# A change to a kernel

A Trainium2 kernel in raw Bass. Each change is traced through the code before it is run; then its result is given, and at the end why.

## The inputs

From the reference program:

~~~python
kernel_name = 'mk_gnn_preln_d2_gnn_r32_e39a25'
~~~

The reference program's inputs, by name, type and shape:

~~~text
x: float32 [3125, 128]
src: int32 [103125]
dst: int32 [103125]
edge_attr_64: float32 [103125, 64]
L0_gnn_W1: float32 [128, 256]
L0_gnn_a_src1: float32 [256]
L0_gnn_a_dst1: float32 [256]
L0_gnn_b1: float32 [256]
L0_gnn_W2: float32 [256, 128]
L0_gnn_a_src2: float32 [128]
L0_gnn_a_dst2: float32 [128]
L0_gnn_b2: float32 [128]
L1_gnn_W: float32 [128, 128]
L1_gnn_att_src: float32 [128]
L1_gnn_att_dst: float32 [128]
L1_gnn_bias: float32 [128]
L1_gnn_We: float32 [64, 128]
L1_gnn_be: float32 [128]
~~~

## The kernel

This version passes the check below. Parts that the changes do not touch are left out, as marked.

~~~python
from collections import namedtuple
from contextlib import ExitStack
import concourse.bass as bass
from concourse import mybir
def gat_stack_kernel(nc, x, edges, apart, W1, a_src1, a_dst1, b1, W2, a_src2, a_dst2, b2,
                     W3, a_src3, a_dst3, b3, out):
    fp32, bf16 = mybir.dt.float32, mybir.dt.bfloat16
    i32, u8, fp8 = mybir.dt.int32, mybir.dt.uint8, mybir.dt.float8e3
    ALU, ACT, AX = mybir.AluOpType, mybir.ActivationFunctionType, mybir.AxisListType
    MAX_OVER_PARTITIONS = bass.bass_isa.ReduceOp.max
    N, D = x.shape
    E = edges.shape[0]
# ... lines 13 to 15 left out
    T = N // P
# ... lines 17 to 33 left out
    RING = 8
# ... lines 35 to 48 left out
    JT = len(SPLIT) - 1
    NT = NC * JT
# ... lines 51 to 60 left out
    with ctx:
# ... lines 62 to 167 left out
        ring = [scratch[0:P, 2 * OH + i * CD:2 * OH + (i + 1) * CD] for i in range(RING)]
        ring.append(gathered[:, :, :].rearrange("p g e -> p (g e)").bitcast(fp32)[:, 1500:1500 + CD])
        slot = [ring[s % RING if s < T - 1 else RING] for s in range(T)]
# ... lines 171 to 175 left out
        raw_at = 2 * OH + RING * CD
# ... lines 177 to 189 left out
        ps = ctx.enter_context(nc.psum_tensor("ps", [128, 8 * 512], fp32))
# ... lines 191 to 214 left out
        def place(t, j):
            return LAST_AT if j and t == NT - 1 else HALF[j][2]
# ... lines 217 to 256 left out
        gen_out = sem("gen_out")
        gen_over = sem("gen_over")
        gen_plane = sem("gen_plane")
        gen_stored = sem("gen_stored")
        counts_done = sem("counts_done")
        g0_ready = sem("g0_ready")
        g0_T = sem("g0_T")
        g0_sb = sem("g0_sb")
        ab0_ps = sem("ab0_ps")
        ab_ready = sem("ab_ready")
        h_ones = sem("h_ones")
        ext_lin = sem("ext_lin")
        ext_ready = sem("ext_ready")
        ext_out = sem("ext_out")
        ext_in = sem("ext_in")
        extg_ready = sem("extg_ready")
        scal_lin = sem("scal_lin")
        sig_ready = sem("sig_ready")
        unit_ready = sem("unit_ready")
        cut_ready = sem("cut_ready")
        back_low = sem("back_low")
        all_ready = sem("all_ready")
        within_lin = sem("within_lin")
        mode_ready = sem("mode_ready")
        b2_added = sem("b2_added")
        b3_added = sem("b3_added")
        exps_ready = sem("exps_ready")
        g_done = sem("g_done")
        rneg_ready = sem("rneg_ready")
        ga_loaded = sem("ga_loaded")
        lines_stored = sem("lines_stored")
        acc_half = sem("acc_half")
        raw_half = sem("raw_half")
        back_ready = sem("back_ready")
        kappa_ready = sem("kappa_ready")
        y_scaled = sem("y_scaled")
        prod_done = sem("prod_done")
        over_done = sem("over_done")
        rowmax_ok = sem("rowmax_ok")
        first_max = sem("first_max")
        pool_done = sem("pool_done")
        uv_ready = sem("uv_ready")
        e_ready = sem("e_ready")
        mx_done = sem("mx_done")
        p_ready = sem("p_ready")
        h_copied = sem("h_copied")
        back_lin = sem("back_lin")
        careful_g0 = sem("careful_g0")
        careful_b2 = sem("careful_b2")
        careful_lin = sem("careful_lin")
        careful_ext = sem("careful_ext")
        careful_extg = sem("careful_extg")
        careful_scal = sem("careful_scal")
        kappa_one = sem("kappa_one")
        arrived = sem("arrived")
        x_again = sem("x_again")
        y_ready = sem("y_ready")
        careful_y = sem("careful_y")
        out_done = sem("out_done")
        rest_in = sem("rest_in")
        rest_e = sem("rest_e")
        rest_mx = sem("rest_mx")
        rest_p = sem("rest_p")
        rest_pe = sem("rest_pe")
        Steps = namedtuple("Steps", "top_done top_T top_max m_lin rows_ready pe_done raw_ready raw_used z_lin rz_ready "
                                    "x_ready ln_lin ln_stats ln_pool ln_ready g_ready feat_T feat_sb h1_ps h1_half "
                                    "h1_rest h1_sb new_ps new_sb res_lin")
        F = Steps(*(sem(name) for name in Steps._fields))
        K = Steps(*(sem("careful_" + name) for name in Steps._fields))
        N_WEIGHTS, N_CONSTS, KEY_STEPS = 15, 8, 9
        LAYERS = 3
        Q = LAYERS * NC
        AHEAD = 5
        PASS_AHEAD = 6
        EARLY_TILES = 15
        LATE = 20
        FEATS = tuple((t, min(t + 4, T)) for t in range(0, T, 4))
        OWN = ((), (15, 17, 19, 21, 23), (1, 4, 6, 8, 10, 12, 14, 16, 18, 20, 22), (1, 4, 7, 10, 13, 16, 18, 20, 22))
        KEYS_TILE = 4
        FEAT_AT = tuple(KEYS_TILE + 2 + r for r in range(len(FEATS)))
# ... lines 337 to 350 stand in the diff
        TURN_MORE = (20, 22)
        At = namedtuple("At", "tops chain kappa z stats pool pe act rest_pe rest_act")
        CAREFUL = (At(1, (3, 4, 5, 6), 6, (8, 9, 10), None, (14,), (12, 15, 21), (14, 17, 23), 18, 20),
                   At(1, (3, 4, 5, 6), 6, (8, 9, 10), (13, 14), (14, 19), (18, None, 21), (16, 20, 23), None, None),
                   At(1, (3, 4, 5, 6), 6, (8, 9, 10), None, (14, 17, 20), (None,) * 3, (None,) * 3, None, None))
        FIRST_LAYER = (None,
                       At(14, (15, 15, 16, 16), 16, (17, 17, 18), None, (23,), (21, 23, 27), (23, 25, 29), 25, 27),
                       At(10, (11, 11, 12, 12), 12, (13, 13, 14), None, (20,), (17, 20, 25), (19, 22, 27), 22, 24),
                       At(4, (5, 5, 6, 6), 6, (7, 7, 8), None, (16,), (13, 16, 22), (15, 18, 24), 19, 21))
        USUAL = (At(1, (3, 4, 5, 6), 6, (8, 9, 10), None, (14,), (12, 15, 21), (14, 17, 23), 18, 20),
                 At(1, (2, 2, 3, 3), 4, (4, 4, 4), (9, 9), (11, 15), (15, None, 17), (14, 16, 19), None, None),
                 At(1, (3, 4, 5, 6), 6, (8, 9, 10), None, (14, 17, 20), (None,) * 3, (None,) * 3, None, None))
        BEFORE_LAST = (At(1, (3, 4, 5, 6), 6, (8, 9, 10), None, (14,), (12, 14, 19), (13, 16, 21), 17, 18),
                       At(1, (2, 2, 3, 3), 4, (4, 4, 4), (9, 9), (11, 15), (15, None, 17), (14, 16, 19), None, None))
        TURN = (At(None, (1, 1, 2, 2), 3, (3, 3, 3), None, (11,), (7, 9, 13), (9, 12, 15), 11, 13),
                At(None, (1, 1, 2, 2), 3, (3, 3, 3), (8, 8), (11, 15), (13, None, 15), (13, 14, 16), None, None))
        EXPS = {(0, 0): 1, (1, 0): 2, (1, EARLY_TILES): 3, (1, LATE): 4, (2, 0): 5, (2, EARLY_TILES): 6, (2, LATE): 7}
        EXT_NO = (1, 2, 4)
        LINES = {(0, 0): 1, (1, 0): 2, (1, EARLY_TILES): 3, (2, 0): 4, (2, EARLY_TILES): 5}
        HALVES = ((0, 3), (3, CT))
        def turn(q):
            return q and q % NC == 0
        def spread_tops(q, k0, k1, s0, s1):
            return tuple((s0 + (k - k0) * (s1 - s0) // (k1 - k0), q, k) for k in range(k0, k1))
        AFTER = T
        FIRST_TOPS = (None,
                      spread_tops(0, AHEAD, T, 0, 13) + spread_tops(1, 0, 10, 14, 25) + spread_tops(1, 10, 14, AFTER, AFTER),
                      spread_tops(1, 14, T, 0, 10) + spread_tops(2, 0, 17, 10, 25) + spread_tops(2, 17, 21, AFTER, AFTER),
                      spread_tops(2, 21, T, 0, 4) + spread_tops(3, 0, T, 4, 24) + spread_tops(4, 0, AHEAD, AFTER, AFTER))
        def pool_tiles(q):
            if q < len(OWN):
                return tuple(s for s in range(T) if s not in OWN[q])
            if q < NC:
                return ODD
            if turn(q):
                return tuple(sorted(ODD + TURN_MORE))
            return tuple(sorted(ODD + MORE[(1 if q < 2 * NC else 0):]))
        POOL_OF = tuple(pool_tiles(q) for q in range(Q))
        FIRST_OWN = {q: {min(s for s in range(t, T) if s not in POOL_OF[q]): t for t in (0, EARLY_TILES, LATE)}
                     for q in range(NC, Q, NC)}
        def post_at(q):
            L = (q - 1) // NC
            if q < len(FIRST_LAYER):
                return FIRST_LAYER[q]
            return TURN[L] if turn(q) else BEFORE_LAST[L] if q % NC == NC - 1 and L < 2 else USUAL[L]
        def in_odd(k, q=None):
            if q in (1, 2):
                return k % 2 == 1 and not any(at_ == AFTER and (c, k) == (q, k_) for at_, c, k_ in FIRST_TOPS[q])
            return k >= AHEAD and k % 2 == 1
        LAST_ODD = max(k for k in range(T) if in_odd(k))
        def tops_before_rows(q):
            if q in (2, 3):
                c, k = min((c, k) for at_, c, k in FIRST_TOPS[q - 1] if at_ == AFTER)
                return c * (T + 1) + k
            return q * (T + 1) if q > 1 else 0
        def top_at(q, k):
            if turn(q) and k >= LATE:
                return (21, 21, 22, 22, 23)[k - LATE]
            return (k - AHEAD) * (T - 3) // (T - 1 - AHEAD)
        def join_at(q):
            return top_at(q, T - 1) if turn(q) else top_at(q, T - 1) + 1
        def rows_at(q):
            return 23 if turn(q) else 22
# ... lines 414 to 420 stand in the diff
            return pool_no(q, s) - act_no(q, s)
        def prod_no(q, s):
            return q * T + s - pool_no(q, s)
        def pass_at(q, s):
            if turn(q) and s >= LATE:
                return q * T + 20 + (s - LATE) // 2
            if q and turn(q - 1) and s < PASS_AHEAD:
                return q * T + max(s - PASS_AHEAD, LATE + 2 - T)
            return q * T + s - PASS_AHEAD
        def slot_free(n):
            s = n % T
            return n - RING if s < RING else n - (RING - 1) if s < T - 1 else n - (T - 1)
        block = ctx.enter_context(nc.Block())
        @block.sync
        def _(sp):
            sp.dma_start(sample_i[:, :], apart[0, :, :]).then_inc(edges_in, 16)
            sp.dma_start(w1[:, :], W1).then_inc(weights_in, 16)
            sp.dma_start(w2[:, :, 0:D], W2.rearrange("(k p) f -> p k f", p=128)).then_inc(weights_in, 16)
            sp.dma_start(w3[:, 0:D], W3).then_inc(weights_in, 16)
            for k in range(KH):
                sp.dma_start(b1c[:, k:k + 1], b1[128 * k:128 * (k + 1)].unsqueeze(1)).then_inc(weights_in, 16)
            for i, a in enumerate((a_src1, a_dst1)):
                for k in range(KH):
                    sp.dma_start(av1[:, k, i:i + 1], a[128 * k:128 * (k + 1)].unsqueeze(1)).then_inc(weights_in, 16)
            for v, pair in ((av2, (a_src2, a_dst2)), (av3, (a_src3, a_dst3))):
                for i, a in enumerate(pair):
                    sp.dma_start(v[:, i:i + 1], a.unsqueeze(1)).then_inc(weights_in, 16)
            sp.dma_start(b2r[:, :], b2.unsqueeze(0).broadcast_to([P, D])).then_inc(weights_in, 16)
            sp.dma_start(b3r[:, :], b3.unsqueeze(0).broadcast_to([P, D])).then_inc(weights_in, 16)
            sp.wait_ge(first_in, 16)
            sp.dma_start(xr[:, :, :], x_v).then_inc(x_in, 16)
            sp.wait_ge(gather_in, 16 * (WG - 1))
            sp.wait_ge(x_in, 16)
            sp.dma_start(edge_sb[:, :, :], edges.rearrange("(p k) c -> p k c", p=P)).then_inc(edges_in, 16)
            sp.wait_ge(edges_in, 32)
            def store(c):
                sp.wait_ge(y_ready, c + 1)
                sp.dma_start(out_v[:, c * CT:(c + 1) * CT, :], xr[:, c * CT:(c + 1) * CT, :]).then_inc(out_done, 16)
            def write_lines(L, t0, t1):
                sp.wait_ge(g_done, LINES[L, t0])
                sp.dma_start(g_d[L, t0 * P:t1 * P].rearrange("(t p) -> p t", p=P), g_row[L % 2][:, t0:t1],
                             allow_slow_non_contiguous=True).then_inc(lines_stored, 16)
            def ga_load(q):
                L, c = q // NC, q % NC
                sp.wait_ge(lines_stored, 16 * LINES[L, 0 if L == 0 or c < EARLY_TILES // CT else EARLY_TILES])
                if q > 1:
                    sp.wait_ge(over_done, act_no(q - 1, 0))
                    sp.wait_ge(first_max, max_no(q - 1, 0))
                if q:
                    sp.wait_ge(ga_loaded, 16 * q)
                sp.dma_start(ga[q % 2], g_d[L, c * CD:(c + 1) * CD].unsqueeze(0).broadcast_to([P, CD])
                             ).then_inc(ga_loaded, 16)
            def write_extremes(e):
                sp.wait_ge(ext_ready, e + 1)
                sp.dma_start(ext_d[e, :].rearrange("(p i) -> p i", i=2), ext[:, :]).then_inc(ext_out, 16)
            def spread_extremes(e):
                sp.wait_ge(ext_out, 16 * (e + 1))
                sp.dma_start(ext_rows, ext_d[e, :].unsqueeze(0).broadcast_to([P, 2 * P])).then_inc(ext_in, 16)
            def chunk(q):
                L, c = q // NC, q % NC
                for s in range(T):
                    if s == 0 and q and q < Q - 1 and c < NC - 1:
                        ga_load(q + 1)
                    if c == NC - 1 and L < LAYERS - 1:
                        if s == 1:
                            write_extremes(2 * L + 1)
                        if s == 3:
                            spread_extremes(2 * L + 1)
                        if s == 9:
                            write_lines(L + 1, 0, EARLY_TILES)
                        if s == 16:
                            ga_load(q + 1)
                    if turn(q):
                        if s == LATE:
                            write_extremes(2 * L)
                        if s == T - 1:
                            spread_extremes(2 * L)
                    if L and c == 1 and s == 1:
                        write_lines(L, EARLY_TILES, T)
                    if L == LAYERS - 1 and c and s == 22:
# ... lines 501 to 541 left out
        def _(pool):
# ... lines 543 to 649 left out
            def first_maximum(q, s):
# ... lines 651 to 653 left out
                if n >= RING and n != T - 1:
# ... lines 655 to 768 left out
        def _(dve):
# ... lines 770 to 925 left out
            for t in range(KEYS_TILE + 1, NT - 1):
# ... lines 927 to 1014 left out
            def product(q, s):
                L, c, n = q // NC, q % NC, q * T + s
                if n >= RING and n != T - 1:
# ... lines 1018 to 1115 left out
            one_hots(NT - 1, 0)
            one_hots(NT - 1, 1)
            dve.wait_ge(half_out[1], NT)
# ... lines 1119 to 1271 left out
        def _(act):
# ... lines 1273 to 1348 left out
                act.wait_ge(S.ln_ready, c + 2)
                act.wait_ge(S.feat_T, NC + c)
                for t in range(CT):
                    last = a_.activation(gn[:, t, :], xr[:, c * CT + t, :], ACT.Relu, bias=nbias[:, t:t + 1],
                                         scale=rstd[:, t:t + 1])
                last.then_inc(S.g_ready, 1)
            def after_sums(S, q, at_, s):
                L, c = q // NC, q % NC
                if s == at_.act[0]:
                    if L == 1:
                        normalise(S, c)
                    if L == 0:
                        copy_featT(S, q)
                if s == at_.act[1]:
                    if L == 0:
                        hidden(S, c)
                    if L == 1:
                        copy_featT(S, q)
                if L == 0 and s == at_.rest_act:
                    hidden_rest(S, c)
                if s == at_.act[2]:
                    new_features(S, q)
            def move_sums(q, halves):
                if q:
                    act.wait_ge(F.raw_used, q)
                if halves:
                    act.wait_ge(acc_half, q + 1)
                else:
                    act.wait_ge(F.pe_done, (q + 1) * T)
                a_.activation(raw[:, 0:3, :], acc3[0], ACT.Copy).then_inc(raw_half, 1)
                if halves:
                    act.wait_ge(F.pe_done, (q + 1) * T)
                a_.activation(raw[:, 3:CT, :], acc3[1], ACT.Copy).then_inc(F.raw_ready, 1)
            def factors(q):
                c = q % NC
                act.wait_ge(back_ready, q + 1)
                a_.activation(kappa[:, c * CT:(c + 1) * CT], back[:, :], ACT.Exp).then_inc(kappa_ready, 1)
            def row_maximum(q, s):
                L, c, n, A = q // NC, q % NC, q * T + s, slot[s]
                k = act_no(q, s)
                if s == min(p for p in POOL_OF[q] if not by_pool(q, p)):
                    act.wait_ge(ga_loaded, 16 * (q + 1))
                    if q == 0:
                        act.wait_ge(rneg_ready, 1)
                    if turn(q):
                        act.wait_ge(rneg_ready, 3 * L - 1)
                if turn(q) and s - 2 < EARLY_TILES <= s:
                    act.wait_ge(rneg_ready, 3 * L)
                if turn(q) and s - 2 < LATE <= s:
                    act.wait_ge(rneg_ready, 3 * L + 1)
                if n >= RING:
                    act.wait_ge(F.pe_done, slot_free(n))
                a_.activation(A, ga[q % 2], ACT.Relu, bias=r_neg[L % 2][:, s:s + 1]).then_inc(over_done, 1)
                act.wait_ge(over_done, k + 1)
                a_.activation(A, A, ACT.Identity, bias=r_src[L % 2][:, s:s + 1]).then_inc(rowmax_ok, 1)
            def count_stage():
                ahead = [p for p in POOL_OF[0] if not by_pool(0, p)]
                for t in range(NT):
                    if 0 < t - KEYS_TILE < WG:
                        copy_keys(t - KEYS_TILE)
                    if t == EXPS_AT:
                        act.wait_ge(sig_ready, 1)
                        exps_dst(0, 0, T)
                        exps_src(0, 0, T)
                        first_negative_r()
                    if t == MOVE_AT:
                        move_sums(0, True)
                    counts_out(t, 0)
                    if t - 1 in FEAT_AT:
                        attention_out(FEAT_AT.index(t - 1))
                    if t in FEAT_AT:
                        features_out(FEAT_AT.index(t))
                    counts_out(t, 1)
                    while ahead and (0, ahead[0]) in EARLY.get(t + 2, ()):
                        row_maximum(0, ahead.pop(0))
                    for p in AHEAD_OF_LAYERS[t]:
                        row_maximum(1, p)
                for p in AHEAD_OF_LAYERS[NT]:
                    row_maximum(1, p)
            def chunk(q):
# ... lines 1429 to 1435 stand in the diff
                        after_sums(F, q - 1, post_at(q), s)
                    if 1 < q <= len(FIRST_LAYER):
                        after_sums(F, q - 2, post_at(q - 1), s + T)
                    if c == NC - 1 and L < LAYERS - 1:
                        if s == 10:
                            act.wait_ge(sig_ready, L + 2)
                            exps_dst(L + 1, 0, EARLY_TILES)
                            exps_src(L + 1, 0, EARLY_TILES)
                        if s == T - 1:
                            act.wait_ge(F.new_sb, q)
                            exps_src(L + 1, EARLY_TILES, LATE)
                    if turn(q):
                        if s == post_at(q).act[2]:
                            act.wait_ge(F.new_sb, q)
                            exps_src(L, LATE, T)
                        if s == 22:
                            exps_dst(L, EARLY_TILES, T)
                    for i in (q, q + 1):
                        for p in POOL_OF[i] if i < Q else ():
                            if pass_at(i, p) == q * T + s:
                                row_maximum(i, p)
            count_stage()
            act.wait_ge(half_out[0], NT + 1)
            act.wait_ge(half_out[1], NT + 1)
            for q in range(1, Q):
                chunk(q)
            factors(Q - 1)
            move_sums(Q - 1, True)
            def exps(A, B, a, al, out_sem):
                a_.activation(A.rearrange("p (t n) -> p t n", n=P), tiles(ROWU), ACT.Exp, bias=a)
                a_.activation(B.rearrange("p (t n) -> p t n", n=P), tiles(ROWV), ACT.Exp,
                              bias=al).then_inc(out_sem, 1)
            def rest_steps(q):
                with act.If(act.value_load(general[0:1, 0:1], min_val=0, max_val=1)):
                    act.wait_ge(K.pe_done, q * T + LEAD)
                    with act.Fori(0, T) as s:
                        act.wait_ge(rest_pe, q * T + s + 1)
                        one = bass.ds(s, 1)
                        exps(slot[LEAD - 1], side_c, ab[q // NC][:, one, 0], a_leak[:, one], rest_e)
            def careful_sums(q):
                act.wait_ge(K.pe_done, (q + 1) * T)
                if q:
                    act.wait_ge(K.raw_used, q)
                a_.activation(raw[:, 0:3, :], acc3[0], ACT.Copy)
                a_.activation(raw[:, 3:CT, :], acc3[1], ACT.Copy).then_inc(K.raw_ready, 1)
            def careful_chunk(q):
                L, c = q // NC, q % NC
                act.wait_ge(K.rows_ready, q + 1)
                for s in range(T):
                    n = q * T + s
                    if n >= LEAD:
                        act.wait_ge(K.pe_done, n - (LEAD - 1))
                    if n:
                        act.wait_ge(p_ready, n)
                    exps(slot[s], side, ab[L][:, s, 0:1], a_leak[:, s:s + 1], e_ready)
                    if c:
                        if s == 3:
                            careful_sums(q - 1)
                        after_sums(K, q - 1, CAREFUL[L], s)
                    if s == LEAD - 1:
                        rest_steps(q)
            def careful():
                act.drain().then_inc(arrived, 1)
                act.wait_ge(arrived, 5)
                act.wait_ge(K.ln_ready, 1)
                for t in range(T):
                    last = a_.activation(hA[:, t, 0:D], xr[:, t, :], ACT.Relu, bias=nbias[:, t:t + 1],
                                         scale=rstd[:, t:t + 1])
                last.then_inc(careful_g0, 1)
                act.wait_ge(careful_g0, 1)
                act.wait_ge(h_ones, 1)
                for L in range(LAYERS):
                    if L:
                        act.wait_ge(K.new_sb, L * NC)
                        act.wait_ge(K.pe_done, L * NC * T)
                    a_.activation(hB3[:, :, :], hA[:, :, :], ACT.Copy).then_inc(h_copied, 1)
                    for c in range(NC):
                        careful_chunk(L * NC + c)
                    careful_sums(L * NC + NC - 1)
                    for s in range(T):
# ... lines 1516 to 1520 left out
        def _(pe):
# ... lines 1522 to 1694 left out
            def count_stage():
                pe.wait_ge(keys_sb, 2)
                for t in range(NT):
# ... lines 1698 to 1705 left out
                    count(t, t == NT - 1)
                    for q, s in EARLY.get(t, ()):
                        first_block(q, s)
            def chunk(q):
                L, c = q // NC, q % NC
                for s in range(SECOND if q == 1 else 0, T):
# ... lines 1712 to 1737 left out
            pe.wait_ge(half_out[0], NT + 1)
            fast_rows(1)
            pe.wait_ge(half_out[1], NT + 1)
            for q in range(1, Q):
                chunk(q)
            def general_counts():
                pe.wait_ge(general_ok, 2)
                with pe.If(pe.value_load(general[0:1, 0:1], min_val=0, max_val=1)):
                    HAND = EX // U
                    pe.wait_ge(half_out[0], NT + 1)
                    pe.wait_ge(half_out[1], NT + 1)
# ... lines 1749 to 1835 left out
~~~

## The check

Each version is built for the chip and then run in the instruction-level simulator with its race detector on. The run must end, and the outputs must be finite and agree with the reference within bounds. A version can fail by a data race, a semaphore race, a deadlock, NaN or inf, wrong values, a read of memory that it has not written, or a refusal by the build. The simulator fills memory that was never written with NaN and refuses most reads of bytes that still belong to an earlier tile.

## Change 1, to the kernel above

~~~diff
--- before.py
+++ after.py
@@ -337,14 +337,17 @@
         EXT_AT = FEAT_AT[-1] + 2
         OVER_AT = EXT_AT + 1
         EXPS_AT = OVER_AT + 1
-        SECOND = 10
-        EARLY_AT, EARLY_TO = EXPS_AT + 4, NT - 1
+        SECOND = 0
+        EARLY_AT, EARLY_TO = EXPS_AT + 4, NT - 4
         EARLY = {t: [] for t in range(NT)}
         for n_ in range(T + SECOND):
             EARLY[EARLY_AT + n_ * (EARLY_TO - EARLY_AT) // (T + SECOND)].append((n_ // T, n_ % T))
         MOVE_AT = max(t for t in range(NT) if any(q == 0 for q, s in EARLY[t])) + 1
-        AHEAD_OF_LAYERS = {t: [p for p in range(SECOND, SECOND + PASS_AHEAD) if p not in OWN[1]
-                               and t == 1 + max(i for i in EARLY if (1, p - RING) in EARLY[i])] for t in range(NT + 1)}
+        def slot_left(p):
+            last = T + p - RING - (1 if p < RING else 0)
+            return 1 + max(t for t in EARLY if divmod(last, T) in EARLY[t])
+        AHEAD_OF_LAYERS = {t: [p for p in range(SECOND, SECOND + PASS_AHEAD) if p not in OWN[1] and t == slot_left(p)]
+                           for t in range(NT + 1)}
         B2_AT = (4, 8, 10, 14, 16)
         ODD = tuple(range(3, T, 2))
         MORE = (0, 6, 12, 18)
@@ -414,7 +417,7 @@
         def pool_no(q, s):
             return sum(len(POOL_OF[i]) for i in range(q)) + sum(1 for i in POOL_OF[q] if i < s)
         def by_pool(q, s):
-            return q == 0 and s % 4 != 3 or q == 1 and s < SECOND
+            return q == 0 and not (s % 4 == 3 and s < 16) or q == 1 and s < SECOND
         def act_no(q, s):
             return sum(1 for i in range(q + 1) for k in POOL_OF[i] if (i, k) < (q, s) and not by_pool(i, k))
         def max_no(q, s):
@@ -1429,7 +1432,7 @@
                 L, c = q // NC, q % NC
                 for s in range(SECOND if q == 1 else 0, T):
                     if q:
-                        if s == 0:
+                        if s == 0 and q > 1:
                             move_sums(q - 1, True)
                         if s == post_at(q).kappa:
                             factors(q - 1)
~~~

### Trace

1. Hunks in order.
- Constants: `SECOND` 10→0; `EARLY_TO` `NT - 1`→`NT - 4`. This alters the keys of `EARLY`, and `MOVE_AT`.
- `AHEAD_OF_LAYERS` now covers p = 0..5 of chunk 1 and takes its time from the new `slot_left`, over the scratch ring slots and `F.pe_done`.
- `by_pool`: tiles (0,19) and (0,23) go from the scalar queue to Pool. This touches `over_done`, `rowmax_ok`, `first_max` and the counts `act_no`, `max_no`.
- Scalar `chunk`: `move_sums(q - 1, True)` at s = 0 only for q > 1. This touches `raw`, `acc3`, `raw_half`, `raw_ready`.

2. Sizes. The tuple `(21, 21, 22, 22, 23)[k - LATE]` with LATE = 20 serves k up to T-1, so T = 25. `HALVES` and `EARLY_TILES // CT` with 15 tiles fit CT = 5, NC = 5. FEATS has 7 entries, so FEAT_AT = 6..12, EXT_AT = 14, OVER_AT = 15, EXPS_AT = 16, EARLY_AT = 20. NT depends on `SPLIT`, which is left out.

3. `EARLY`. With S = NT-24, entry n goes to 20 + n*S//25, n = 0..24, all of chunk 0. For S between 1 and 25 the last one, n = 24, falls at NT-5. No key leaves the range, provided that NT > 24. `MOVE_AT` = NT-4, which is below NT, so the scalar `count_stage` does reach `move_sums(0, True)`.

4. Are chunk 0's sums moved exactly once? Before, scalar `chunk(1)` began at s = 10 and never met s = 0. Now `range(SECOND if q == 1 else 0, T)` begins at 0, and a second `move_sums(0)` would have added to `raw_half` and `F.raw_ready`. The clause `s == 0 and q > 1` stops that. The one call at MOVE_AT waits `acc_half` >= 1 and `F.pe_done` >= 25. TensorE issues block (0,24) after count NT-5, and its `count_stage` issues no chunk 1 block, so `pe_done` = 25 needs nothing that stands after the move on the scalar queue in the printed lines.

5. `slot_left`. For p = 0: last = 25+0-8-1 = 16, which gives (0,16). Slot 0 holds tiles 0, 8, 16 of chunk 0; tile 24 has `ring[8]`. For p = 5: last = 21, slot 5 holds 5, 13, 21. So the last user is named rightly for 0..5, and `max` is never over nothing, since 16..21 are all in `EARLY`. Without the extra 1 it would name (0,17), slot 1.

6. Does the wait in `row_maximum(1, p)` match? n = 25+p >= 8, s < RING, so `slot_free` = n-8 = 17+p: blocks 0..16+p done. That covers the reader of slot p. The write `a_.activation(A, ga[q % 2], ...)` is behind it. Its second pass waits `over_done` >= k+1. Ordered.

7. Could that wait block the scalar queue for ever? (1,p) is issued at t = 1 + the t of (0,16+p), after `counts_out(t, 1)`. TensorE issued that block after count t-1, which the scalar queue has already evacuated. The row maxima that it needs are by Pool (16..21 all have s >= 16), so no scalar instruction behind the wait feeds them. DVE's product order is left out; the placement, one step after the block, is the same relation as the old `t == 1 + max(...)`. No cycle in the printed lines.

8. Order of scalar passes against `act_no`. q = 0 passes by the scalar queue are now 3, 7, 11, 15, numbers 0..3. (1,0) has number 4. Had 19 and 23 stayed, (0,23) would be issued at its t minus 2, perhaps after (1,0) at t(16)+1, and the counts in `over_done` would name wrong tiles. With `s < 16` tile 15 is issued at t(15)-2, before t(16)+1. The six then come in the order 0..5, as t(16+p) does not fall and each list is ascending. The numbers 4..9 fit.

9. Handover to `chunk(1)`. `pass_at(1, p)` = 25 + p - 6. Loop position s = 0 gives 25, hence p = 6; s = 1 gives 7. Tiles 0..5 have 19..24, never met by a chunk loop, and are the ones taken ahead. Each pass tile is made once. At s = 24, i = 1 would ask for p = 30, which does not exist; for i = 2, p = 5 has 50 + 5 - 6 = 49, met there. No gap at the boundary.

10. First reads of `ga[1]`. The minimum of `POOL_OF[1]` not by Pool is now 0, so (1,0) waits `ga_loaded` >= 32. `ga_load(1)` waits only on `lines_stored` and `ga_loaded` 16; its call line is left out, but chunk 1 used it during the count stage before as well. The load needs no scalar pass.

11. Reuse of `ga[0]` by `ga_load(2)`: `over_done` >= `act_no(1, 0)` = 4 and `first_max` >= `max_no(1, 0)` = 25-4 = 21. Both totals follow the new split. `over_done` 4 is the (0,15) pass, and one queue increments in sequence number by step 8. All readers of chunk 0 are covered.

12. Is (0,11) on the scalar queue able to hang? It waits `slot_free(11)` = 3 by the rule s >= RING: n-7 = 4, blocks 0..3. So the first number is corrected: it waits for 4. It is issued at t(11)-2; block (0,3) lies about 8S/25 steps earlier than (0,11). If t(3) <= t(11)-1, count t(3) only needs evacuations already issued. With NT = 35, t(3) = 21 and t(11) = 24. The old spacing (NT-21)/35 per tile is close to the new (NT-24)/25, so the margin is of the old size. Tile 15 waits for 8 blocks: t(7) = 23, t(15) = 26 in the same example. It closes there, for that NT.

13. Pool for (0,19): `first_maximum` has `if n >= RING and n != T - 1`, whose wait is left out; 23 and 24 fall in the same form. `ring[8]` lies in `gathered`; (0,24) is now later than before, so the keys have been read longer ago.

14. Accumulators. TensorE must not begin (1,0) before the scalar queue has read `acc3`. Before, that wait belonged to `first_block(1, 0)`; now (1,0) is in TensorE's `chunk(1)`, whose lines are left out. Chunks 2 and up meet s = 0 in that same function. Whether its condition admits q = 1 cannot be seen.

15. Post steps. `FIRST_LAYER[1]` has chain 15, kappa 16, act 23, all beyond 10, so starting at 0 repeats none. `FIRST_TOPS[1]` has positions 0..13 for chunk 0; a loop starting at 0 meets each of them. `OWN[1]` = 15, 17, ... is untouched.

16. Weighing. The printed hunks agree with each other: slot ownership, pass numbering, single move, chunk handover. The riskiest new access is the scalar write of slot p for (1,p) during the count stage, closed by `act.wait_ge(F.pe_done, slot_free(n))`. What remains is the hidden s = 0 handling of chunk 1 on TensorE, DVE and Pool, where a missing accumulator wait would be a race. The forecast is a pass.

Verdict before the run: it passes the check (chance of passing: 75 in 100).

### Result

The version passed the check. It also gave the right result on a Trainium2 chip.

## Why change 1 passed

A near version failed with a data race:

~~~text
PsumBankConflict: PSUM bank conflict (core 0): Activation READ(ps) and the earlier PE WRITE(ps) both use PSUM bank 0, partitions 0-31, and nothing orders them: the earlier instruction is PE instruction #1470 and engine Activation is only synchronized with PE instructions through #1463.
Prior Instruction I-12885 :  PE Matmult out=[dt.float32@ps_set+129:[[4096, 125], [1, 129]]] in=[dt.float32@hB_set:[[3225, 125], [1, 129]], dt.float32@scratch_set+8317:[[13960, 125], [1, 125]]] start_tensor_calc=False stop_tensor_calc=False tile_size=(128, 128) tile_position=(0, 0) 
[cut]
~~~

From that version to this one:

~~~diff
--- before.py
+++ after.py
@@ -1433,5 +1433,5 @@
                 for s in range(SECOND if q == 1 else 0, T):
                     if q:
-                        if s == 0:
+                        if s == 0 and q > 1:
                             move_sums(q - 1, True)
                         if s == post_at(q).kappa:
~~~

With `SECOND = 0`, the scalar `chunk(1)` starts at s = 0. Chunk 0's sums have already been moved there by `if t == MOVE_AT: move_sums(0, True)`. The easiest break is a second move, and `if s == 0 and q > 1:` prevents it.

The near version has only `if s == 0:`, so q = 1 calls `move_sums(0, True)` again. Its waits cannot hold it: `if q:` skips `raw_used`, while `acc_half` >= 1 and `F.pe_done` >= 25 were met at the first move. It therefore reads `acc3` in `ps` with no new order against TensorE, which by then may be adding chunk 1's blocks. The message reports this: an Activation READ(ps) and PE #1470's WRITE(ps) in bank 0, partitions 0-31, with Activation synchronized only through #1463. That #1470 belongs to a chunk 1 block is likely; the message names no chunk.

The deciding rule comes from the message and from the Trainium skill's PSUM page: two engines on one bank and quadrant need an order. The page says that such a collision on trn2 raises an error and spoils reads. The near version was not run on a chip. The second call would also raise `raw_half` and `F.raw_ready` once too often.

The trace in hindsight. The forecast was right. Step 4 decided it: one move at `MOVE_AT`, with the repeat stopped by `q > 1`. It named the extra increments but not the unordered read of `acc3` that the near version's run reported.

Step 12 is false in "`slot_free(11)` = 3": 11 - 7 = 4, as the step itself then gives. Step 15 is false in "positions 0..13 for chunk 0": `spread_tops(0, AHEAD, T, 0, 13)` ends at 19*13//20 = 12, so 0..12. Step 13 is false in "23 and 24 fall in the same form": tile 24 has n = 24 = T - 1, so `n != T - 1` excludes it from that branch; only 23 falls in the form of 19.

Steps 7, 13 and 14 left doubts on lines left out, and step 12 used NT = 35 as an example. The pass settles them for the simulator, and the correct chip result agrees.

To carry over. When a loop's start moves back over a position that also does one-time work, check whether that work is already done elsewhere. A repeated call whose cumulative semaphore waits were met the first time orders nothing against the next chunk's writes.
